# Naming of the completion semaphores for the closing edge-result stores, with their waits on three engines, and layout of one hook table

A Trainium2 kernel in raw Bass, reviewed for correctness before it was run.

## The reference

~~~python
import numpy as np
import jax
import jax.numpy as jnp
def _softmax(x, axis=-1):
    return jax.nn.softmax(x, axis=axis)
def _gelu(x):
    return jax.nn.gelu(x, approximate=True)
def _silu(x):
    return jax.nn.silu(x)
def _sigmoid(x):
    return jax.nn.sigmoid(x)
def _layernorm(x, axis=-1, eps=1e-05):
    m = jnp.mean(x, axis=axis, keepdims=True)
    v = jnp.var(x, axis=axis, keepdims=True)
    return (x - m) / jnp.sqrt(v + eps)
def _scatter_add(tgt, idx, src, axis=0):
    return tgt.at[idx].add(src)
def _segment_sum(src, seg, n):
    return jax.ops.segment_sum(src, seg, n)
kernel_name = 'mk_gnn_preln_d2_gnn_r64_c1830c'
def setup_inputs(seed: int=0):
    np.random.seed(seed)
    _w = jnp.asarray
    def _rec_inputs():
        import jax
        import jax.numpy as jnp
        _gk = jax.random.key(seed)
        x = -0.0001126 + 1 * jax.random.normal(jax.random.fold_in(_gk, 1), (10000, 768), jnp.float32)
        src = jax.random.randint(jax.random.fold_in(_gk, 2), (2500,), 0, 10000, jnp.int32)
        dst = jax.random.randint(jax.random.fold_in(_gk, 3), (2500,), 0, 10000, jnp.int32)
        _o = jnp.argsort(dst, stable=True)
        src = src[_o]
        dst = dst[_o]
        return (x, src, dst)
    x, src, dst = _rec_inputs()
    def _L0_gnn_setup():
        import jax, jax.numpy as jnp
        import numpy as np
        N_NODES = 10000
        N_EDGES = 100000
        DIM = 768
        NEG_SLOPE = 0.2
        def gat_conv(x, src, dst, W, att_src, att_dst, bias, num_nodes):
            h = x @ W
            a_s = h @ att_src
            a_d = h @ att_dst
            e = jax.nn.leaky_relu(a_s[src] + a_d[dst], NEG_SLOPE)
            m = jax.ops.segment_max(e, dst, num_segments=num_nodes)
            e = jnp.exp(e - m[dst])
            denom = jax.ops.segment_sum(e, dst, num_segments=num_nodes)
            alpha = e / denom[dst]
            msg = alpha[:, None] * h[src]
            out = jax.ops.segment_sum(msg, dst, num_segments=num_nodes)
            return out + bias
        key = jax.random.key(seed)
        ks = jax.random.split(key, 12)
        s = 1.0 / np.sqrt(DIM)
        inp = {'x': jax.random.normal(ks[0], (N_NODES, DIM), dtype=jnp.float32), 'edge_index': jax.random.randint(ks[1], (2, N_EDGES), 0, N_NODES, dtype=jnp.int64), 'W1': jax.random.normal(ks[2], (DIM, DIM), dtype=jnp.float32) * s, 'att_src1': jax.random.normal(ks[3], (DIM,), dtype=jnp.float32) * s, 'att_dst1': jax.random.normal(ks[4], (DIM,), dtype=jnp.float32) * s, 'b1': jnp.zeros((DIM,), dtype=jnp.float32), 'W2': jax.random.normal(ks[5], (DIM, DIM), dtype=jnp.float32) * s, 'att_src2': jax.random.normal(ks[6], (DIM,), dtype=jnp.float32) * s, 'att_dst2': jax.random.normal(ks[7], (DIM,), dtype=jnp.float32) * s, 'b2': jnp.zeros((DIM,), dtype=jnp.float32)}
        return inp
    _L0_gnn_all = _L0_gnn_setup()
    _L0_gnn_in = {k: v for k, v in _L0_gnn_all.items() if k in ('W1', 'att_src1', 'att_dst1', 'b1', 'W2', 'att_src2', 'att_dst2', 'b2')}
    del _L0_gnn_all
    def _L1_gnn_setup():
        import jax, jax.numpy as jnp
        import numpy as np
        N_NODES = 10000
        D = 768
        N_EDGES = 2500
        def gcn_conv(x, W, b, src, dst, n_nodes):
            h = x @ W
            deg = jax.ops.segment_sum(jnp.ones_like(dst, dtype=h.dtype), dst, num_segments=n_nodes)
            dinv = jnp.where(deg > 0, jax.lax.rsqrt(deg), 0.0)
            norm = dinv[src] * dinv[dst]
            msgs = h[src] * norm[:, None]
            out = jax.ops.segment_sum(msgs, dst, num_segments=n_nodes)
            return out + b
        def add_self_loops(edge_index, n_nodes):
            loop = jnp.arange(n_nodes, dtype=edge_index.dtype)
            src = jnp.concatenate([edge_index[0], loop])
            dst = jnp.concatenate([edge_index[1], loop])
            return (src, dst)
        key = jax.random.key(seed)
        k1, k2, k3, k4 = jax.random.split(key, 4)
        x = jax.random.normal(k1, (N_NODES, D), dtype=jnp.float32)
        edge_index = jax.random.randint(k2, (2, N_EDGES), 0, N_NODES, dtype=jnp.int32)
        glorot = float(np.sqrt(6.0 / (D + D)))
        W1 = jax.random.uniform(k3, (D, D), jnp.float32, -glorot, glorot)
        W2 = jax.random.uniform(k4, (D, D), jnp.float32, -glorot, glorot)
        b1 = jnp.zeros((D,), jnp.float32)
        b2 = jnp.zeros((D,), jnp.float32)
        return {'x': x, 'W1': W1, 'b1': b1, 'W2': W2, 'b2': b2, 'edge_index': edge_index}
    _L1_gnn_all = _L1_gnn_setup()
    _L1_gnn_in = {k: v for k, v in _L1_gnn_all.items() if k in ('W1', 'b1', 'W2', 'b2')}
    del _L1_gnn_all
    return {'x': x, 'src': src, 'dst': dst, 'L0_gnn_W1': _L0_gnn_in['W1'], 'L0_gnn_att_src1': _L0_gnn_in['att_src1'], 'L0_gnn_att_dst1': _L0_gnn_in['att_dst1'], 'L0_gnn_b1': _L0_gnn_in['b1'], 'L0_gnn_W2': _L0_gnn_in['W2'], 'L0_gnn_att_src2': _L0_gnn_in['att_src2'], 'L0_gnn_att_dst2': _L0_gnn_in['att_dst2'], 'L0_gnn_b2': _L0_gnn_in['b2'], 'L1_gnn_W1': _L1_gnn_in['W1'], 'L1_gnn_b1': _L1_gnn_in['b1'], 'L1_gnn_W2': _L1_gnn_in['W2'], 'L1_gnn_b2': _L1_gnn_in['b2']}
def reference(x, src, dst, L0_gnn_W1, L0_gnn_att_src1, L0_gnn_att_dst1, L0_gnn_b1, L0_gnn_W2, L0_gnn_att_src2, L0_gnn_att_dst2, L0_gnn_b2, L1_gnn_W1, L1_gnn_b1, L1_gnn_W2, L1_gnn_b2):
    import jax
    import jax.numpy as jnp
    def _L0_gnn_ref(x, edge_index, W1, att_src1, att_dst1, b1, W2, att_src2, att_dst2, b2):
        import jax, jax.numpy as jnp
        import numpy as np
        N_NODES = 10000
        N_EDGES = 100000
        DIM = 768
        NEG_SLOPE = 0.2
        def gat_conv(x, src, dst, W, att_src, att_dst, bias, num_nodes):
            h = x @ W
            a_s = h @ att_src
            a_d = h @ att_dst
            e = jax.nn.leaky_relu(a_s[src] + a_d[dst], NEG_SLOPE)
            m = jax.ops.segment_max(e, dst, num_segments=num_nodes)
            e = jnp.exp(e - m[dst])
            denom = jax.ops.segment_sum(e, dst, num_segments=num_nodes)
            alpha = e / denom[dst]
            msg = alpha[:, None] * h[src]
            out = jax.ops.segment_sum(msg, dst, num_segments=num_nodes)
            return out + bias
        n = x.shape[0]
        loops = jnp.arange(n, dtype=edge_index.dtype)
        src = jnp.concatenate([edge_index[0], loops])
        dst = jnp.concatenate([edge_index[1], loops])
        h = gat_conv(x, src, dst, W1, att_src1, att_dst1, b1, n)
        h = jax.nn.relu(h)
        out = gat_conv(h, src, dst, W2, att_src2, att_dst2, b2, n)
        return out
    def _L1_gnn_ref(x, W1, b1, W2, b2, edge_index):
        import jax, jax.numpy as jnp
        import numpy as np
        N_NODES = 10000
        D = 768
        N_EDGES = 2500
        def gcn_conv(x, W, b, src, dst, n_nodes):
            h = x @ W
            deg = jax.ops.segment_sum(jnp.ones_like(dst, dtype=h.dtype), dst, num_segments=n_nodes)
            dinv = jnp.where(deg > 0, jax.lax.rsqrt(deg), 0.0)
            norm = dinv[src] * dinv[dst]
            msgs = h[src] * norm[:, None]
            out = jax.ops.segment_sum(msgs, dst, num_segments=n_nodes)
            return out + b
        def add_self_loops(edge_index, n_nodes):
            loop = jnp.arange(n_nodes, dtype=edge_index.dtype)
            src = jnp.concatenate([edge_index[0], loop])
            dst = jnp.concatenate([edge_index[1], loop])
            return (src, dst)
        n = x.shape[0]
        src, dst = add_self_loops(edge_index, n)
        h = gcn_conv(x, W1, b1, src, dst, n)
        h = jax.nn.relu(h)
        out = gcn_conv(h, W2, b2, src, dst, n)
        return out
    edge_index = jnp.stack([src, dst])
    h = jnp.maximum(_layernorm(x, axis=-1), 0.0)
    x = x + _L0_gnn_ref(h, edge_index, L0_gnn_W1, L0_gnn_att_src1, L0_gnn_att_dst1, L0_gnn_b1, L0_gnn_W2, L0_gnn_att_src2, L0_gnn_att_dst2, L0_gnn_b2)
    h = jnp.maximum(_layernorm(x, axis=-1), 0.0)
    x = x + _L1_gnn_ref(h, L1_gnn_W1, L1_gnn_b1, L1_gnn_W2, L1_gnn_b2, edge_index)
    return x
_drawn_inputs = setup_inputs
def setup_inputs(seed=0):
    import zlib
    import numpy as np
    out = dict(_drawn_inputs(seed))
    spreads = {'L0_gnn_b1': (0.0, 0.1),
     'L0_gnn_b2': (0.0, 0.1),
     'L1_gnn_b1': (0.0, 0.1),
     'L1_gnn_b2': (0.0, 0.1)}
    factors = {'L0_gnn_att_src1': 3.496,
     'L0_gnn_att_dst1': 8.0,
     'L0_gnn_att_src2': 6.991,
     'L0_gnn_att_dst2': 8.0}
    for name, (base, spread) in spreads.items():
        noise = np.random.default_rng([zlib.crc32(name.encode()), seed]).standard_normal(out[name].shape)
        drawn = base * np.exp(spread * noise) if base else spread * noise
        out[name] = jnp.asarray(drawn.astype(out[name].dtype))
    for name, factor in factors.items():
        out[name] = (out[name] * factor).astype(out[name].dtype)
    return out
~~~

## The kernel before

This version passed the check below.

Parts that the change does not touch are left out, as marked.

~~~python
from contextlib import ExitStack
import concourse.bass as bass
from concourse import mybir
P = 128
F32 = mybir.dt.float32
F16 = mybir.dt.float16
I32 = mybir.dt.int32
ALU = mybir.AluOpType
ACT = mybir.ActivationFunctionType
AX_X = mybir.AxisListType.X
RMAX = bass.bass_isa.ReduceOp.max
NEG_SLOPE = 0.2
EPS = 1e-5
TINY = 1e-30
FAR = 1e30
EXPONENT = 0x7F800000
UP = 2.0 ** 12
UP_LN = 2.0 ** 10
class Tile:
    def __init__(self, phase, at, i=None, step=4):
        self.phase, self.at, self.i, self.step = phase, at, i, step
    def plus(self, k):
        phase, at = self.phase, self.at + k
        if self.i is None and at >= phase["n"] and phase["next"]:
            phase, at = phase["next"], at - phase["n"]
        elif self.i is None and at < 0 and phase["before"]:
            phase, at = phase["before"], at + phase["before"]["n"]
        return Tile(phase, at, self.i, self.step)
    def exists(self, k):
        return self.i is not None or 0 <= self.plus(k).at < self.plus(k).phase["n"]
    def count(self, before, every=1):
        c = (before + self.at) // every
        return c if self.i is None else self.i * (self.step // every) + c
    @property
    def g(self):
# ... lines 36 to 52 left out
    def layer_uses(self):
        return (self.phase["first"] + self.at) // 2 if self.i is None else self.i * (self.step // 2) + (self.phase["first"] + self.at) // 2
def wait(e, sem, value):
    if not isinstance(value, int) or value > 0:
        e.wait_ge(sem, value)
def run_windows(e, phase, window, hooks=None):
    n = phase["n"]
    t = 0 if phase["before"] else -4
# ... lines 61 to 86 left out
def build(nc, x, src, dst, w, att_src, att_dst, bias, out):
    N, D = x.shape
    E = src.shape[0]
    KC = D // P
    HALF = D // 2
    NT = -(-N // P)
    NP = NT * P
    LAST = N - (NT - 1) * P
    EC = -(-E // P)
    ER = -(-E // EC)
    assert ER * EC == E and EC * P == -(-E // P) * P
    EP = EC * P
    SLOTS = P - 1
    ET = EC
    assert ET * SLOTS >= E and (ET - 1) * SLOTS < E
    PAD = NP - 1
    assert PAD >= N
    FREE = (NP - E - 1) // P
    MIXED = NT - FREE
    AGG = NP
    ROWS = NP + ET * P
    COLS = 12
    SHARE = [tuple(range(3 * r, 3 * r + 3)) for r in range(4)]
    RANKED = 2 + 2 * ET
    ORDER = RANKED + 4
    ORDERED = ORDER + 4 * (-(-NT // COLS))
    assert ORDERED + 4 <= NT
    phases = {}
    g = 0
    for layer in (1, 2, 3, 4):
        if layer == 1:
            phases["1"] = dict(layer=1, n=NT, g0=0, first=0, mixed=False,
                               loops=[(2, ET // 2, "rank"), (ORDER, ET // 4, "order+mask"),
                                      (ORDER + ET, -(-NT // COLS) - ET // 4, "order")])
            g = NT
            continue
        phases[f"{layer}f"] = dict(layer=layer, n=FREE, g0=g, first=0, mixed=False,
                                   loops=[(2, ET // 2, "edges"), (3 + 2 * ET, (FREE - 7 - 2 * ET) // 4, None)])
        phases[f"{layer}m"] = dict(layer=layer, n=MIXED, g0=g + FREE, first=FREE, mixed=True,
                                   loops=[(3, (MIXED - 7) // 4, None)])
        g += NT
    for name, ph in phases.items():
        ph["name"] = name
        ph["before"] = ph["next"] = None
        ph["edge0"] = {1: 0, 2: 0, 3: ET, 4: 2 * ET}[ph["layer"]]
    chain = [phases[k] for k in ("2f", "2m", "3f", "3m", "4f", "4m")]
    for one, two in zip([phases["1"]] + chain, chain):
        one["next"], two["before"] = two, one
    def all_slots(first, tiles):
        return [(first % 2, 16 * -(-tiles // 2)), (1 - first % 2, 16 * (tiles // 2))]
    table = {n: nc.dram_tensor(f"rows_{n}", [ROWS, D], F32).ap() for n in (1, 2, 3, 4)}
    pos_of = nc.dram_tensor("pos_of", [NP, 1], I32).ap()
    x1_rows = nc.dram_tensor("x1_rows", [NP, D], F32).ap()
    base_rows = nc.dram_tensor("base_rows", [MIXED * P, D + 1], F32).ap()
    ctx = ExitStack()
    with ctx:
        def sb(name, shape, dt=F32):
            return ctx.enter_context(nc.sbuf_tensor(name, shape, dt))
        def sem(name):
            return ctx.enter_context(nc.semaphore(name))
# ... lines 147 to 158 left out
        base_out = [sb(f"base_out{s}", [P, D + 1]) for s in range(2)]
        pre_out = [b[:, 0:D] for b in base_out]
        bn = [sb(f"bn{s}", [P, 12]) for s in range(2)]
        mv = [sb(f"mv{s}", [P, 2]) for s in range(4)]
# ... lines 163 to 170 left out
        idx_b = [sb(f"idx_b{s}", [P, 1], I32) for s in range(2)]
        idx_o = [sb(f"idx_o{s}", [P, 1], I32) for s in range(2)]
        bias_bc = {n: sb(f"bias_bc{n}", [P, D]) for n in (1, 2, 3, 4)}
        atts_bc = {n: sb(f"atts_bc{n}", [P, D]) for n in (1, 2)}
# ... lines 175 to 241 left out
        ps_z = ctx.enter_context(nc.psum_tensor("ps_z", [P, 2, 512], F32))
        ps_h = [ctx.enter_context(nc.psum_tensor(f"ps_h{s}", [P, 2, 512], F32)) for s in range(2)]
        ps_e = ctx.enter_context(nc.psum_tensor("ps_e", [P, 2, 512], F32))
        SPLIT = HALF + 1
# ... lines 246 to 263 left out
        x_loaded = [sem(f"x_loaded{s}") for s in range(2)]
        in_ready = {name: [sem(f"in_ready{name}_{s}") for s in range(2)] for name in phases if name != "1"}
        in_used = sem("in_used")
        x_ready = [sem(f"x_ready{s}") for s in range(2)]
# ... lines 268 to 299 left out
        pos_idx = sem("pos_idx")
        pos_kept = sem("pos_kept")
        pos_found = [sem(f"pos_found{k}") for k in range(2)]
        mid_in = sem("mid_in")
        place_ready = sem("place_ready")
        place_used = sem("place_used")
        dst_diag = sem("dst_diag")
        mask_mm = sem("mask_mm")
        mask_part = sem("mask_part")
        mask_ready = sem("mask_ready")
        perm_ready = sem("perm_ready")
        sqrt_in = sem("sqrt_in")
        sqrt_done = sem("sqrt_done")
        eidx_ready = sem("eidx_ready")
        e_rows = [sem(f"e_rows{s}") for s in range(2)]
        dots_done = sem("dots_done")
        score_done = sem("score_done")
        lrelu_done = sem("lrelu_done")
        score_fixed = sem("score_fixed")
        diag_ready = sem("diag_ready")
        score_rows = sem("score_rows")
        arg_done = sem("arg_done")
        top_done = sem("top_done")
        max_done = sem("max_done")
        negmax_ready = sem("negmax_ready")
        weights_done = sem("weights_done")
        weights_turned = sem("weights_turned")
        weights_ready = sem("weights_ready")
        plain_ready = sem("plain_ready")
        carry_ready = sem("carry_ready")
        e_summed = sem("e_summed")
        den_done = sem("den_done")
        den_inv = sem("den_inv")
        edge_done = sem("edge_done")
        e_out_ready = sem("e_out_ready")
        e_stored = sem("e_stored")
        base_stored = [sem(f"base_stored{s}") for s in range(2)]
        base_idx_ready = sem("base_idx_ready")
        last_idx_ready = sem("last_idx_ready")
        last_in = [sem(f"last_in{s}") for s in range(4)]
        f_stored = [sem(f"f_stored{s}") for s in range(2)]
        block = ctx.enter_context(nc.Block())
        GATS = (1, 2)
        def w_view(t):
            return t[:, :].rearrange("p (c n) -> p c n", c=KC)
        def psum_pair(t):
            return t[:, :, 0:HALF]
        def pair(t):
            return t[:, :].rearrange("p (a n) -> p a n", a=2)
        def pair3(t):
            return t[:, :, :].rearrange("p (a c) n -> p a (c n)", a=2)
        def ln_count(t):
            return t.count(t.phase["g0"] if t.phase["layer"] == 1 else t.phase["g0"] - NT)
        def top_count(t):
            return t.count(t.phase["g0"] - NT if t.phase["layer"] == 2 else t.phase["g0"] - 2 * NT)
        @block.sync
        def _(sp):
            def load_w(layer):
                if layer > 1:
                    sp.wait_ge(w_ready, layer - 1)
                sp.dma_start(w_view(w_raw), w[layer].rearrange("(c p) n -> p c n", p=P)).then_inc(w_loaded, 16)
            def row_of(v):
                return bass.AP(v.tensor, v.offset, [[0, P], [1, v.shape[0]]])
            def load_x(t):
                if t.i is None and t.at == NT - 1:
                    wait(sp, z_ready, t.g - 1)
                    sp.dma_start(row_in[t.slot][0:LAST, :], x[(NT - 1) * P:N, :]).then_inc(x_loaded[t.slot], 16)
                    return
                wait(sp, z_ready, t.g - 1)
                at = t.count(0) * P
                sp.dma_start(row_in[t.slot][:, :], x[bass.ds(at, P), :]).then_inc(x_loaded[t.slot], 16)
            def store(t):
                wait(sp, row_ready, t.g + 1)
                sp.dma_start(table[t.phase["layer"]][bass.ds(t.pos * P, P), :], row_out[t.slot][:, :]).then_inc(row_stored[t.slot], 16)
            def window1(t, side, i, r):
                if t.exists(-1):
                    store(t.plus(-1))
                if t.exists(4) and t.plus(4).phase["layer"] == 1:
                    load_x(t.plus(4))
            def load(t):
                s, ago = t.slot, t.count(t.phase["g0"] - NT)
# ... lines 381 to 390 left out
            def window(t, side, i, r):
                if t.exists(4) and t.plus(4).phase["name"] in ("3f", "4f"):
                    load(t.plus(4))
                if t.exists(-1):
                    store(t.plus(-1))
                b = t.plus(1)
                if t.exists(1) and b.phase["layer"] == 4:
                    if b.i is None and b.pos < 2:
                        sp.wait_ge(in_used, b.g - NT - 1)
                    else:
                        wait(sp, x1_used, b.pos - 1)
                    sp.wait_ge(x1_stored[1 - b.slot], (b.layer_uses + 1) * 16)
                    sp.dma_start(row_in2[b.slot][:, :], x1_rows[bass.ds(b.pos * P, P), :]).then_inc(x1_loaded[b.slot], 16)
                b = t.plus(3)
                if t.exists(3) and b.phase["layer"] == 3:
                    wait(sp, x1_ready, b.pos + 1)
                    sp.dma_start(x1_rows[bass.ds(b.pos * P, P), :], pre[b.slot][:, :]).then_inc(x1_stored[b.slot], 16)
                b = t.plus(-1)
                if t.exists(-1) and b.phase["name"] == "4m":
                    sp.wait_ge(res_ready, b.pos + 1)
                    sp.dma_start(base_rows[bass.ds(b.count(0) * P, P), :], base_out[b.slot][:, :]).then_inc(base_stored[b.slot], 16)
                if side == "edges":
                    gat = t.phase["layer"] - 1 in GATS
                    j, _, there = edge_tile(i, r // 2 - (1 if gat else 0), ET)
                    if there and r % 2 == (0 if gat else 1):
                        edge_store(t.phase["layer"] - 1, j + t.phase["edge0"], j)
            load_w(1)
            sp.wait_ge(graph_padded, 1)
            sp.dma_start(e_src[0:ER, :], src.rearrange("(p c) -> p c", c=EC)).then_inc(graph_loaded, 16)
            sp.dma_start(e_dst[0:ER, :], dst.rearrange("(p c) -> p c", c=EC)).then_inc(graph_loaded, 16)
            sp.dma_start(row_cmp[:, 0:E].bitcast(I32), row_of(dst)).then_inc(graph_loaded, 16)
            sp.sem_inc(e_stored, 16)
            def load_params():
                for n in (1, 2, 3, 4):
                    sp.dma_start(bias_bc[n][:, :], row_of(bias[n])).then_inc(params_loaded, 16)
                for n in GATS:
                    sp.dma_start(atts_bc[n][:, :], row_of(att_src[n])).then_inc(params_loaded, 16)
                    sp.dma_start(attd_bc[n][:, :], row_of(att_dst[n])).then_inc(params_loaded, 16)
            def store_positions():
                sp.wait_ge(pos_ready, 1)
                sp.dma_start(pos_of.rearrange("(h l) a -> h (l a)", l=P), pos_t[0:NT, :]).then_inc(pos_stored, 16)
            run_windows(sp, phases["1"], window1, {0: lambda: load_w(2), RANKED + 3: store_positions, ORDERED: load_params, ORDERED + 2: lambda: load_w(3)})
            for phase in chain:
                run_windows(sp, phase, window, {56: lambda: load_w(4)} if phase["name"] == "2f" else None)
            for s, v in all_slots(phases["4f"]["g0"], NT):
                sp.wait_ge(res_stored[s], v)
            for s, v in all_slots(0, ET):
                sp.wait_ge(f_stored[s], v)
        @block.gpsimd
        def _(pool):
            def gate():
                pool.sem_inc(pool_gate, 1)
            def gather(to, idx, rows, done):
                pool.indirect_dma_start(out=to, out_offset=None, in_=rows,
                                        in_offset=bass.IndirectOffsetOnAxis(ap=idx[:, 0:1], axis=0)).then_inc(done, 16)
            def scatter(rows, idx, frm, done, limit=None):
                more = {} if limit is None else dict(bounds_check=limit, oob_is_err=False)
                pool.indirect_dma_start(out=rows, out_offset=bass.IndirectOffsetOnAxis(ap=idx[:, 0:1], axis=0),
                                        in_=frm, in_offset=None, **more).then_inc(done, 16)
            def norm_factors(t):
                s, k = t.slot4, ln_count(t)
                wait(pool, mean_var, k + 1)
                gate()
                nc.gpsimd.tensor_scalar(veps[s][:, :], mv[s][:, 1:2], EPS, UP_LN ** -2, ALU.add, ALU.mult).then_inc(var_eps, 1)
                pool.wait_ge(var_eps, k + 1)
                nc.gpsimd.tensor_tensor(rstd[s][:, :], veps[s][:, :], half_neg[:, :], ALU.pow).then_inc(rstd_done, 1)
                pool.wait_ge(rstd_done, k + 1)
                gate()
                nc.gpsimd.tensor_scalar(nmr[s][:, :], mv[s][:, 0:1], rstd[s][:, 0:1], -1.0, ALU.mult, ALU.mult).then_inc(norm_ready, 1)
            def window1(t, side, i, r):
                if side == "order+mask":
                    find_positions(i * 4 + r)
                if t.exists(3) and t.plus(3).phase["layer"] == 1:
                    norm_factors(t.plus(3))
                if t.exists(4) and t.plus(4).phase["layer"] == 2:
                    load(t.plus(4))
                if side == "order+mask":
                    keep_positions(i * 4 + r)
            def find_positions(j):
                nc.gpsimd.tensor_copy(idx_s[0][:, :], sorted_src[:, bass.ds(j, 1)])
                nc.gpsimd.tensor_copy(idx_d[0][:, :], sorted_dst_i[:, bass.ds(j, 1)]).then_inc(pos_idx, 1)
                pool.wait_ge(pos_idx, j + 1)
                gate()
                gather(pos_got[:, 0:1], idx_s[0], pos_of, pos_found[0])
                gather(pos_got[:, 1:2], idx_d[0], pos_of, pos_found[1])
            def keep_positions(j):
                for k, to in enumerate((pos_src, pos_dst)):
                    pool.wait_ge(pos_found[k], j * 16 + 16)
                    gate()
                    nc.gpsimd.tensor_copy(to[:, bass.ds(j, 1)], pos_got[:, k:k + 1]).then_inc(pos_kept, 1)
            def load(t):
                phase, s, k = t.phase, t.slot, t.count(t.phase["g0"] - NT)
                if t.i is None and t.at == 0 and phase["mixed"]:
                    pool.wait_ge(e_stored, 16 * (phase["edge0"] + ET + 1))
                if t.i is None and k < 2:
                    pool.wait_ge(z_ready, t.g - 1)
                wait(pool, in_used, k - 1)
                rows = ROWS if phase["mixed"] else NP
                if phase["name"] == "2f" and t.i is None and t.at < 6:
                    ahead = t.at + 2 + -(-E // P)
                    rows = ahead * P
# ... lines 492 to 507 left out
            def store_result(t):
                s = t.slot
                pool.wait_ge(res_ready, t.pos + 1)
                gate()
                nc.gpsimd.tensor_copy(idx_o[s][:, :], perm_out[:, bass.ds(t.pos, 1)]).then_inc(idx_out_ready, 1)
                pool.wait_ge(idx_out_ready, t.pos + 1)
                gate()
                scatter(out, idx_o[s], pre_out[s][:, :], res_stored[s], N - 1)
            def edge_rows(layer, h, slot, j):
                of_src, of_dst = (sorted_src, sorted_dst_i) if layer == 1 else (pos_src, pos_dst)
# ... lines 518 to 549 left out
            nc.gpsimd.affine_select(upper[:, :], ones[:, :], [[1, P]], ALU.is_gt, 0.0, base=0, channel_multiplier=-1).then_inc(consts_ready, 1)
            def all_max(layer):
                pool.wait_ge(w_max, layer)
                nc.gpsimd.partition_all_reduce(w_scale[:, layer - 1, 1:2], w_scale[:, layer - 1, 0:1], P, RMAX).then_inc(w_max_all, 1)
            def sqrt_degree():
                pool.wait_ge(sqrt_in, 1)
                nc.gpsimd.tensor_tensor(dinv[:, :], perm_f[:, 2, :], work[:, 2, :], ALU.pow).then_inc(sqrt_done, 1)
            all_max(1)
            run_windows(pool, phases["1"], window1,
                        {2: lambda: all_max(2), ORDER: lambda: pool.wait_ge(pos_stored, 16),
                         ORDERED + 1: lambda: pool.wait_ge(perm_ready, 1),
                         ORDERED + 3: sqrt_degree})
            pool.wait_ge(pos_kept, 2 * ET)
            for phase in chain:
                def rows_complete(layer=phase["layer"] - 1):
                    for s, v in all_slots(0, layer * NT):
                        pool.wait_ge(row_stored[s], v)
                def first_edges(phase=phase, rows_complete=rows_complete):
                    rows_complete()
                    edge_rows(phase["layer"] - 1, phase["edge0"], 0, 0)
                hooks = {} if phase["mixed"] else {1: first_edges}
                if phase["name"] == "2f":
                    hooks[0] = lambda: all_max(3)
                if phase["name"] == "2m":
                    hooks[0] = lambda: all_max(4)
                run_windows(pool, phase, window, hooks)
            for s, v in all_slots(0, 4 * NT):
                pool.wait_ge(row_stored[s], v)
            for s, v in all_slots(phases["4m"]["g0"], MIXED):
                pool.wait_ge(base_stored[s], v)
            def last_rows(at, i=None):
                slot, j = at % 4, at if i is None else i * 4 + at
                pool.wait_ge(last_idx_ready, j + 1)
                gate()
                gather(last_src[slot], last_idx[slot][:, 0:1], table[4][0:NP, :], last_in[slot])
                gather(last_base[slot], last_idx[slot][:, 1:2], base_rows, last_in[slot])
            def last_store(at, i=None):
                s, j = at % 2, at if i is None else i * 4 + at
                pool.wait_ge(edge_done, j + (3 * ET + 3))
                if i is not None or at > 0:
                    pool.wait_ge(f_stored[1 - s], ((at + 1) // 2 if i is None else i * 2 + (at + 1) // 2) * 16)
                gate()
                scatter(out, idx_o[s], pre_out[s][:, :], f_stored[s], N - 1)
            for at in range(4):
                last_rows(at)
            last_store(0)
            with pool.Fori(0, ET // 4 - 1) as i:
                for at in range(4):
                    last_rows(at + 4, i)
                    last_store(at + 1, i)
            for at in range(ET - 3, ET):
                last_store(at)
        @block.scalar
        def _(act):
            def split_w(layer):
                act.wait_ge(w_scaled, layer)
                act.wait_ge(w_loaded, 16 * layer)
                if layer == 4:
                    act.wait_ge(h_ready, NT)
                nc.scalar.activation(w_hi[w_of[layer]][:, :, :], w_view(w_raw), ACT.Copy,
                                     scale=w_scale[:, layer - 1, 3:4]).then_inc(w_hi_ready, 1)
            def window(t, side, i, r):
                edges, gat, e0 = side == "edges", t.phase["layer"] - 1 in GATS, t.phase["edge0"]
                if edges:
                    j, slot, there = edge_tile(i, r // 2, ET)
                    before, _, was_there = edge_tile(i, r // 2 - 1, ET)
                if edges and gat and r % 2 == 0 and was_there:
                    weights_turn(before + e0)
                if t.exists(-1):
                    b = t.plus(-1)
                    wait(act, h_ready, b.g + 1)
                    wait(act, row_stored[b.slot], b.slot_uses * 16)
                    if b.phase["layer"] == 1:
                        scale = w_scale[:, 0, 0:1]
                    else:
                        act.wait_ge(grow_ready, b.count(b.phase["g0"] - NT) + 1)
                        scale = grow[b.slot4][:, 0:1]
                    if b.phase["layer"] == 4:
                        wait(act, x1_used, b.pos - 1)
                    nc.scalar.activation(pair(row_out[b.slot]), psum_pair(ps_h[b.slot]), ACT.Copy,
                                         scale=scale).then_inc(row_ready, 1)
                if t.exists(1):
                    b = t.plus(1)
                    wait(act, z_turned, b.g + 1)
                    wait(act, h_ready, b.g - 1)
                    nc.scalar.activation(pair3(z_hi[b.slot]), psum_pair(ps_z), ACT.Copy).then_inc(z_hi_ready, 1)
                if t.exists(2):
                    b = t.plus(2)
                    layer = b.phase["layer"]
                    wait(act, z_turned, b.g - 1)
                    if layer in (1, 3):
                        act.wait_ge(norm_ready, ln_count(b) + 1)
                        if layer == 1:
                            wait(act, x_loaded[b.slot], (b.slot_uses + 1) * 16)
                        frm = row_in[b.slot] if layer == 1 else pre[b.slot]
                        nc.scalar.activation(z[b.slot][:, :], frm[:, :], ACT.Relu, bias=nmr[b.slot4][:, 0:1],
# ... lines 646 to 674 left out
            split_w(1)
            run_windows(act, phases["1"], window, {RANKED + 1: lambda: split_w(2)})
            for phase in chain:
                run_windows(act, phase, window, {"2f": {43: lambda: split_w(3)}, "2m": {15: lambda: split_w(4)}}.get(phase["name"]))
            def last_carry(j, at, per_slot):
                to, slot = last_src[at % 4], at % 2
# ... lines 681 to 695 left out
        def _(pe):
            def turn(t):
                wait(pe, z_ready, t.g + 1)
                wait(pe, z_lo_ready, t.g)
                for c in range(KC):
                    last = nc.tensor.transpose(ps_z[:, c // 3, (c % 3) * P:(c % 3 + 1) * P],
                                               z[t.slot][:, c * P:(c + 1) * P], ident[:, :])
                last.then_inc(z_turned, 1)
            def products(t, side_step):
                layer, s = t.phase["layer"], t.slot
                wait(pe, z_lo_ready, t.g + 1)
                wait(pe, row_ready, t.g - 1)
                hi, lo = w_hi[w_of[layer]], w_lo[w_of[layer]]
                for c in range(KC):
                    for zp, wp in ((z_hi, hi), (z_hi, lo), (z_lo, hi)):
                        for a in range(2):
                            last = nc.tensor.matmul(ps_h[s][:, a, 0:HALF], zp[s][:, c, :], wp[:, c, a * HALF:(a + 1) * HALF],
                                                    start=(c == 0 and zp is z_hi and wp is hi),
                                                    stop=(c == KC - 1 and zp is z_lo))
                    if c == KC - 1:
                        last.then_inc(h_ready, 1)
# ... lines 717 to 729 left out
            def window(t, side, i, r):
                layer = t.phase["layer"]
                if t.exists(1):
                    turn(t.plus(1))
                if t.i is None and t.at == 0 and layer > 1:
                    pe.wait_ge(w_ready, layer)
                def side_step(k):
# ... lines 737 to 741 left out
                    if side == "edges" and k == 0:
# ... lines 743 to 750 left out
                        elif r % 2 == 1 and there:
                            h = j + e0
                            pe.wait_ge(diag_ready, h + 1)
                            pe.wait_ge(carry_ready, h + 1)
                            wait(pe, edge_done, h + 2)
                            nc.tensor.matmul(e_small, ones[:, :], e_diag[:, :], start=True, stop=True,
                                             skip_group_check=True).then_inc(score_rows, 1)
# ... lines 758 to 797 left out
            clear().then_inc(mid_mm, 1)
            run_windows(pe, phases["1"], window, {0: lambda: pe.wait_ge(w_ready, 1), RANKED: prefixes,
                                                  RANKED + 2: turn_positions, RANKED + 3: clear_for_order})
            for phase in chain:
                run_windows(pe, phase, window, {0: clear_for_edges} if phase["name"] == "2f" else None)
            def last_mm(h, slot, rows):
                pe.wait_ge(carry_ready, h + 1)
# ... lines 805 to 814 left out
        def _(dve):
# ... lines 816 to 820 left out
            V = nc.vector
# ... lines 822 to 839 left out
            def prepare(t):
# ... lines 841 to 845 left out
                if layer in (1, 3):
                    rows = row_in[s]
                    if layer == 3:
                        rows = pre[s]
                        dve.wait_ge(x_ready[s], (t.layer_uses + 1) * 16)
                        wait(dve, x1_stored[s], t.layer_uses * 16)
                        wait(dve, z_ready, t.g - 1)
                        k = t.count(t.phase["g0"] - NT)
                        V.tensor_tensor(pre[s][:, :], row_in[s][:, :], row_in2[s][:, :], ALU.add).then_inc(in_used, 1)
# ... lines 855 to 868 left out
                n = top_count(t)
                wait(dve, z_ready, t.g - 1)
                if layer == 4 and t.i is None and t.pos < 2:
                    dve.wait_ge(x1_stored[s], 16 * (NT // 2 + 1 - s))
                b = bias_bc[layer - 1]
# ... lines 874 to 889 left out
            def low_parts(t):
                wait(dve, z_hi_ready, t.g + 1)
                V.tensor_tensor(pair3(z_lo[t.slot]), psum_pair(ps_z), pair3(z_hi[t.slot]), ALU.subtract).then_inc(z_lo_ready, 1)
            def result(t):
                s = t.slot
                wait(dve, row_ready, t.g + 1)
                dve.wait_ge(x1_loaded[s], (t.layer_uses + 1) * 16)
                wait(dve, res_stored[s], t.layer_uses * 16)
                if t.phase["mixed"]:
                    if t.at > 1 or t.i is not None:
                        dve.wait_ge(base_stored[s], t.phase_uses * 16)
                    V.tensor_scalar(base_out[s][:, D:D + 1], dinv[:, bass.ds(t.pos, 1)], 1.0, None, ALU.mult)
                    V.scalar_tensor_tensor(pre_out[s], row_out[s][:, :], dinv[:, bass.ds(t.pos, 1)], row_in2[s][:, :],
                                           ALU.mult, ALU.add).then_inc(x1_used, 1)
                else:
                    V.tensor_tensor(pre_out[s], row_out[s][:, :], row_in2[s][:, :], ALU.add).then_inc(x1_used, 1)
                dve.wait_ge(x1_used, t.pos + 1)
                V.tensor_tensor(pre_out[s][:, :], pre_out[s][:, :], bias_bc[4][:, :], ALU.add).then_inc(res_ready, 1)
            def edge_dots(layer, h, slot, per_slot, which):
                if 0 in which:
# ... lines 910 to 915 left out
            def edge_scores(h, slot):
                wait(dve, weights_done, h)
                V.tensor_scalar(score[:, :], dots[:, 0:2], dots[:, 2:3], None, ALU.add).then_inc(score_done, 1)
                dve.wait_ge(score_done, h + 1)
# ... lines 920 to 984 left out
            def node_positions():
# ... lines 986 to 997 left out
                A, C = before[:, 0, :], before[:, 1, :]
# ... lines 999 to 1114 left out
                V.tensor_copy(perm[:, :], perm_f[:, 0, :])
                V.scalar_tensor_tensor(perm_out[:, :], perm_f[:, 2, :], float(NP), perm_f[:, 0, :], ALU.mult, ALU.add)
                V.tensor_scalar(perm_x[:, :], perm_f[:, 0, :], float(N - 1), None, ALU.min)
                step(V.tensor_scalar(work[:, 0, :], perm_f[:, 2, :], 0.0, None, ALU.is_gt))
                step(V.tensor_tensor(work[:, 1, :], perm_f[:, 1, :], node_id[:, :], ALU.subtract))
                step(V.tensor_tensor(work[:, 1, :], work[:, 1, :], work[:, 0, :], ALU.mult))
                step(V.tensor_tensor(pos_agg[:, :], work[:, 1, :], node_id[:, :], ALU.add))
                for s in range(2):
                    step(V.memset(eg[s][:, D:D + 1], 1.0))
                dve.sem_inc(perm_ready, 1)
            def degrees():
                dve.wait_ge(params_loaded, 16 * 8)
                step(V.tensor_scalar(perm_f[:, 2, :], perm_f[:, 2, :], 1.0, None, ALU.add))
                step(V.memset(work[:, 2, :], -0.5))
                dve.sem_inc(sqrt_in, 1)
            def dinv_exact():
                dve.wait_ge(sqrt_done, 1)
                step(V.tensor_tensor(work[:, 0, :], dinv[:, :], dinv[:, :], ALU.mult))
                step(V.tensor_tensor(work[:, 0, :], work[:, 0, :], perm_f[:, 2, :], ALU.mult))
                step(V.tensor_scalar(work[:, 0, :], work[:, 0, :], -0.5, 1.5, ALU.mult, ALU.add))
                step(V.tensor_tensor(dinv[:, :], dinv[:, :], work[:, 0, :], ALU.mult))
            run_windows(dve, phases["1"], window,
                        {-1: lambda: low_w(1), 0: start_order, 2: lambda: max_w(2), RANKED: lambda: (scale_w(2), keep_ranks()), RANKED + 1: node_positions,
                         RANKED + 2: last_edges, RANKED + 3: node_places,
                         ORDER + ET: lambda: low_w(2),
                         ORDERED: order_complete, ORDERED + 2: degrees})
            def grow3():
                scale_w(3)
                step(V.tensor_scalar(dinv_grow[:, 0, :], dinv[:, :], w_scale[:, 2, 2:3], 1.0 / UP_LN, ALU.mult, ALU.mult))
            def grow4():
                scale_w(4)
                step(V.tensor_scalar(dinv_grow[:, 1, :], dinv[:, :], w_scale[:, 3, 2:3], None, ALU.mult))
            for phase in chain:
                run_windows(dve, phase, window, {"2f": {0: lambda: (dinv_exact(), max_w(3)), 43: grow3, 55: lambda: low_w(3)},
                                                 "2m": {0: lambda: max_w(4), 15: grow4, 16: lambda: low_w(4)}}.get(phase["name"]))
            def last_result(j, at, turn):
                h, s, base = j + 3 * ET, at % 2, last_base[at % 4]
                dve.wait_ge(e_summed, h + 2)
                if not isinstance(j, int) or j < ET - 1:
                    dve.wait_ge(carry_ready, h + 2)
                wait(dve, f_stored[s], (turn * 2 + at // 2) * 16)
                V.tensor_copy(idx_o[s][:, :], sorted_dst_i[:, bass.ds(j, 1)])
                by = base[:, D:D + 1]
                V.scalar_tensor_tensor(pre_out[s][:, 0:SPLIT], ps_h[s][:, 0, 0:SPLIT], by, base[:, 0:SPLIT], ALU.mult, ALU.add)
                V.scalar_tensor_tensor(pre_out[s][:, SPLIT:D], ps_h[s][:, 1, 0:D - SPLIT], by, base[:, SPLIT:D],
                                       ALU.mult, ALU.add).then_inc(edge_done, 1)
            V.tensor_scalar(pos_base[:, :], pos_dst[:, :], -FREE * P, None, ALU.add).then_inc(base_idx_ready, 1)
            dve.wait_ge(base_idx_ready, 1)
            def last_indices(j, at):
                V.tensor_copy(last_idx[at % 4][:, 0:1], pos_src[:, bass.ds(j, 1)])
                V.tensor_copy(last_idx[at % 4][:, 1:2], pos_base[:, bass.ds(j, 1)]).then_inc(last_idx_ready, 1)
            for s, v in all_slots(phases["4f"]["g0"], NT):
                dve.wait_ge(res_stored[s], v)
            for s, v in all_slots(phases["4m"]["g0"], MIXED):
                dve.wait_ge(base_stored[s], v)
            def last_turn(at, i=None, more=True):
                j = at if i is None else i * 4 + at
                if i is not None or at < ET - 1:
                    edge_plain(j + (1 + 3 * ET), j + 1)
                last_result(j, at, 0 if i is None else i)
                if more:
                    last_indices(j + 4, at)
            for at in range(4):
                last_indices(at, at)
            edge_plain(3 * ET, 0)
            for at in range(3):
                last_turn(at)
            with dve.Fori(0, ET // 4 - 2) as i:
                for at in range(3, 7):
                    last_turn(at, i)
            for at in range(ET - 5, ET):
                last_turn(at, more=at < ET - 4)
_INS = ["x", "src", "dst", "L0_gnn_W1", "L0_gnn_att_src1", "L0_gnn_att_dst1", "L0_gnn_b1", "L0_gnn_W2", "L0_gnn_att_src2",
        "L0_gnn_att_dst2", "L0_gnn_b2", "L1_gnn_W1", "L1_gnn_b1", "L1_gnn_W2", "L1_gnn_b2"]
def kernel(**inputs):
    import numpy as _np
    import concourse.bacc as _bacc
    from concourse import mybir as _mybir
    from concourse.bass_utils import run_bass_kernel_spmd as _run
    nc = _bacc.Bacc("TRN2", target_bir_lowering=False, num_devices=1)
    arrays, a = {}, {}
    for name in _INS:
        v = _np.ascontiguousarray(inputs[name])
        arrays[f"in_{name}"] = v
        a[name] = nc.dram_tensor(f"in_{name}", v.shape, _mybir.dt.from_np(v.dtype), kind="ExternalInput").ap()
    out = nc.dram_tensor("out", inputs["x"].shape, _mybir.dt.float32, kind="ExternalOutput").ap()
# ... lines 1201 to 1207 left out
~~~

## The change

The change gives the pair of semaphores that count the final scatters of edge results into `out` a name that matches its neighbours `last_in`, `last_idx_ready` and `last_store`. It also breaks an over-long call on the sync engine in two. The instruction streams, wait values and buffers are meant to stay as they were.

~~~diff
--- before.py
+++ after.py
@@ -336,9 +336,9 @@
         base_stored = [sem(f"base_stored{s}") for s in range(2)]
         base_idx_ready = sem("base_idx_ready")
         last_idx_ready = sem("last_idx_ready")
         last_in = [sem(f"last_in{s}") for s in range(4)]
-        f_stored = [sem(f"f_stored{s}") for s in range(2)]
+        last_stored = [sem(f"last_stored{s}") for s in range(2)]
         block = ctx.enter_context(nc.Block())
         GATS = (1, 2)
         def w_view(t):
             return t[:, :].rearrange("p (c n) -> p c n", c=KC)
@@ -428,15 +428,16 @@
                     sp.dma_start(attd_bc[n][:, :], row_of(att_dst[n])).then_inc(params_loaded, 16)
             def store_positions():
                 sp.wait_ge(pos_ready, 1)
                 sp.dma_start(pos_of.rearrange("(h l) a -> h (l a)", l=P), pos_t[0:NT, :]).then_inc(pos_stored, 16)
-            run_windows(sp, phases["1"], window1, {0: lambda: load_w(2), RANKED + 3: store_positions, ORDERED: load_params, ORDERED + 2: lambda: load_w(3)})
+            run_windows(sp, phases["1"], window1, {0: lambda: load_w(2), RANKED + 3: store_positions,
+                                                   ORDERED: load_params, ORDERED + 2: lambda: load_w(3)})
             for phase in chain:
                 run_windows(sp, phase, window, {56: lambda: load_w(4)} if phase["name"] == "2f" else None)
             for s, v in all_slots(phases["4f"]["g0"], NT):
                 sp.wait_ge(res_stored[s], v)
             for s, v in all_slots(0, ET):
-                sp.wait_ge(f_stored[s], v)
+                sp.wait_ge(last_stored[s], v)
         @block.gpsimd
         def _(pool):
             def gate():
                 pool.sem_inc(pool_gate, 1)
@@ -586,11 +587,11 @@
             def last_store(at, i=None):
                 s, j = at % 2, at if i is None else i * 4 + at
                 pool.wait_ge(edge_done, j + (3 * ET + 3))
                 if i is not None or at > 0:
-                    pool.wait_ge(f_stored[1 - s], ((at + 1) // 2 if i is None else i * 2 + (at + 1) // 2) * 16)
+                    pool.wait_ge(last_stored[1 - s], ((at + 1) // 2 if i is None else i * 2 + (at + 1) // 2) * 16)
                 gate()
-                scatter(out, idx_o[s], pre_out[s][:, :], f_stored[s], N - 1)
+                scatter(out, idx_o[s], pre_out[s][:, :], last_stored[s], N - 1)
             for at in range(4):
                 last_rows(at)
             last_store(0)
             with pool.Fori(0, ET // 4 - 1) as i:
@@ -1151,9 +1152,9 @@
                 h, s, base = j + 3 * ET, at % 2, last_base[at % 4]
                 dve.wait_ge(e_summed, h + 2)
                 if not isinstance(j, int) or j < ET - 1:
                     dve.wait_ge(carry_ready, h + 2)
-                wait(dve, f_stored[s], (turn * 2 + at // 2) * 16)
+                wait(dve, last_stored[s], (turn * 2 + at // 2) * 16)
                 V.tensor_copy(idx_o[s][:, :], sorted_dst_i[:, bass.ds(j, 1)])
                 by = base[:, D:D + 1]
                 V.scalar_tensor_tensor(pre_out[s][:, 0:SPLIT], ps_h[s][:, 0, 0:SPLIT], by, base[:, 0:SPLIT], ALU.mult, ALU.add)
                 V.scalar_tensor_tensor(pre_out[s][:, SPLIT:D], ps_h[s][:, 1, 0:D - SPLIT], by, base[:, SPLIT:D],
~~~

## The check

The check is the build for the chip, then a run in the instruction-level simulator with its race detector on. The run must end, and the outputs must be finite and agree with the reference within bounds. The ways it can end:

A. it passes
B. a data race: two accesses to the same memory (SBUF, PSUM or DRAM) that nothing orders, a PSUM bank conflict among them
C. a semaphore race: a wait that different increments can meet, or an increment or clear that is not ordered with a wait and can change what the wait sees
D. deadlock or hang: instructions wait on each other for ever, whether the build finds the cycle, the simulator stops, or the run times out
E. NaN or inf turns up in an output or on the way
F. wrong values: finite, but they differ from the reference by more than the check allows
G. a read of memory that was never written or still holds another tile's data, or an access out of bounds
H. the build refuses the kernel: no space, an operand or instruction that the hardware rules do not allow, or a check of the builder such as low-precision accumulation
I. the chip stops the program with an error

## The review, before the run

The new code differs from a passing version in one identifier and one line break. Three things could go wrong: a missed use of the old name, a collision with the new one, or a count that moved with the edit.

**Missed uses.** The pair is created once, as `last_stored = [sem(f"last_stored{s}") for s in range(2)]`. The visible uses number five: the sync engine's final wait, two in `last_store` (wait and scatter), one in `last_result`, and the declaration. All are renamed, and no `f_stored` remains in the shown text. A leftover in the omitted lines would raise `NameError` while the program is built. The likeliest places are `last_carry` on the scalar engine and `last_mm` on the tensor engine. Their work is on `last_src`, `carry_ready` and `ps_h`. Reuse of `pre_out` and `idx_o`, which this pair guards, concerns only the vector and gpsimd engines, and both are shown.

**Collision.** Names nearby are `last_in`, `last_idx_ready`, `last_src`, `last_base`, `last_idx`, and the functions `last_rows`, `last_store`, `last_result`, `last_turn`. None is `last_stored`; `last_store` is a distinct name. No visible function assigns `last_stored` locally, so the closures resolve to the list. Creation order and the number of semaphores are unchanged.

**Counts, gpsimd.** N = 10000 and E = 2500 give NT = 79, EC = ET = 20, FREE = 59, MIXED = 20. `last_store` runs once for tile 0. `pool.Fori(0, ET // 4 - 1)` makes four trips of four for tiles 1 to 16, and `range(17, 20)` adds three. That is 20 scatters, ten per slot. Each signals 16, as the Trainium skill's "DMA: Bandwidth & Descriptors" requires, so each semaphore ends at 160. `all_slots(0, ET)` yields (0, 160) and (1, 160), which the sync engine awaits.

**Scatter to scatter.** Tile j waits on the other slot.
- Tile 1 wants 16 on slot 0, which is store 0.
- Tile 4 (trip 0, at = 4) wants 32 on slot 1, stores 1 and 3.
- Tile 17 wants 144 on slot 0, the nine even stores 0 to 16.

Each wait needs every store issued on that semaphore so far, so no partial completion of a later DMA can satisfy it.

**Buffer reuse on the vector engine.** `wait(dve, last_stored[s], (turn * 2 + at // 2) * 16)` guards the write of `idx_o[s]` and `pre_out[s]`.
- Tile 3 wants 16 on slot 1: store 1 landed.
- Tile 14 (turn 2, at 6) wants 112 on slot 0: stores 0 to 12, seven of them.
- Tile 15 (static) wants 112 on slot 1: stores 1 to 13.

Tiles 0 and 1 have value 0 and skip the wait, but the earlier `res_stored` and `base_stored` waits cover the first reuse of those buffers.

**Progress.** Tile j's result waits only for store j-2, and store j waits for result j and store j-1. This has no cycle. `last_indices` increments 4 + 3 + 12 + 1 = 20 times against 20 calls of `last_rows`.

**Line break.** The wrapped `run_windows(sp, phases["1"], ...)` keeps the same four keys and callables inside its parentheses: `0`, `RANKED + 3`, `ORDERED`, `ORDERED + 2`. Hook order is unchanged.

**Shapes, dtypes, PSUM, numerics.** No operand, index, tile, bank or engine changes. The scatter keeps its bound `N - 1`, and `last_result` still reads the same `ps_h` slices. Generated instructions should be identical apart from a semaphore label, so no new race, NaN or rounding can arise.

The place that deserves the least trust is the omitted scalar and tensor tail code, since an old name there would stop the build. The ownership of the guarded buffers makes that unlikely.

Chances: A 96%, B 0.5%, C 0.5%, D 0.5%, E 0.2%, F 0.4%, G 0.2%, H 1.5%, I 0.2%.

Forecast: A.

## The result

The version passed the check.

## Why

The version before the change passed the same check. The diff shows only a rename of one pair of semaphores and a line break inside one call, so the schedule was already shown to work. What was left to get wrong was the names.

**Every use moved.** The pair is made by `last_stored = [sem(f"last_stored{s}") for s in range(2)]`. It is used in the sync engine's final wait, twice in `last_store` and once in `last_result`. A use left as `f_stored` in code that the build runs would have been a Python `NameError`, since the old list no longer exists. The pass therefore rules out such a use in the lines left out too.

**The new name is not shadowed.** The gpsimd body defines a function `last_store`, one letter short of the list's name. Had the list been called `last_store`, that local function would have hidden it, and `last_store[1 - s]` would have tried to subscript a function. `last_in` was also taken, by a list of four that `last_rows` indexes with `at % 4`.

**Scatter after scatter.** In `last_store`, `pool.wait_ge(last_stored[1 - s], ...)` waits on the other slot. Tile 1 needs 16 on slot 0, which store 0 supplies. Tile 17 needs 144 on slot 0, which the nine even stores 0 to 16 supply. At most one of these scatters is in flight, and each wait asks for all increments issued so far on its semaphore. Had the edit written `last_stored[s]`, tile 1 would have waited for 16 on slot 1. Store 1 is the first to signal there, and it stands after the wait in the same stream, so gpsimd would have hung.

**Buffers used again.** `idx_o[s]` and `pre_out[s]` are written by the vector engine in `last_result` and read by the scatter two tiles earlier. The order is kept by `wait(dve, last_stored[s], (turn * 2 + at // 2) * 16)`. Tile 3 needs 16 on slot 1, which is store 1. Tile 14 is turn 2, at 6, and needs 112 on slot 0, which is the seven even stores 0 to 12. With the two slots swapped there, an even tile would wait for the store one later and an odd tile for the store one earlier; the odd tile's buffer would then be covered by the wait of the even tile before it in the same stream, so such a slip need not show as a race. For tiles 0 and 1 the value is 0 and `wait` emits nothing. The vector engine's waits on `res_stored` and `base_stored`, just before the tail, cover the earlier readers.

**The end of the program.** `last_store` runs 1 + 16 + 3 = 20 times, ten per slot, so each semaphore ends at 160. That is what `all_slots(0, ET)` gives the sync engine for both slots.

**The hook table.** The wrapped call keeps the keys `0`, `RANKED + 3`, `ORDERED` and `ORDERED + 2` with the same functions.

**Not settled.** No comparison of the two built programs is shown, so that they are identical apart from a label is an inference from the diff. The variants with a slip described above were not run.

## On a chip

The rename gives a chip nothing new to decide, but no run on a chip is shown for either version. What the waits on this pair rest on there is that a full count of 16 per scatter means the data has landed, which the Trainium skill's "DMA: Bandwidth & Descriptors" states, and the shown waits on the pair ask for full counts of everything issued so far on the semaphore.

## The review in hindsight

The review was right. The step that decided it was to reduce the diff to one identifier and a line break against a passing version, list every use of the old name, and check the new one against its neighbours, `last_store` among them. The counts of 160, 144 and 112 agree with the loops.

One sentence is too strong: "Tile j's result waits only for store j-2". `last_result` also waits on `e_summed` and, for all but the final tile, on `carry_ready`, so the argument that there is no cycle was not complete as written. The conclusion stands because the diff leaves those waits alone and the version before passed with them.

The remaining worry, an old name in the scalar or tensor tail, was reasonably placed, and the passed build closes it.

## What to carry to other kernels

When a semaphore is renamed, list every increment and every wait on all engines, and check the new name against local functions and lists in each engine's body, since one of the same name would shadow it. Then recount one early trip, one trip inside the loop and one after it, because an edit that touches a wait line can also move a slot index or a value. When the diff leaves every operand and count of a passing version alone, the earlier pass carries most of the weight.
